# A change to a kernel

A Trainium2 kernel in Tile for eight cores. Each change is traced through the code before it is run; then its result is given, and at the end why.

## The inputs

From the reference program:

~~~python
kernel_name = 'mk_adj_preln_d4_adj_r2_1638ee'
~~~

The reference program's inputs, by name, type and shape, before any split over the cores:

~~~text
x: bfloat16 [3327, 64]
adj: bfloat16 [3327, 3327]
L0_gnn_W1: bfloat16 [64, 64]
L0_gnn_wih1: bfloat16 [192, 64]
L0_gnn_whh1: bfloat16 [192, 64]
L0_gnn_bih1: bfloat16 [192]
L0_gnn_bhh1: bfloat16 [192]
L0_gnn_W2: bfloat16 [64, 64]
L0_gnn_wih2: bfloat16 [192, 64]
L0_gnn_whh2: bfloat16 [192, 64]
L0_gnn_bih2: bfloat16 [192]
L0_gnn_bhh2: bfloat16 [192]
L1_gnn_W: bfloat16 [64, 64]
L1_gnn_att_self: bfloat16 [8, 8]
L1_gnn_att_neigh: bfloat16 [8, 8]
L1_gnn_bias: bfloat16 [8, 8]
L2_gnn_W0: bfloat16 [64, 64]
L2_gnn_b0: bfloat16 [64]
L2_gnn_W1: bfloat16 [64, 64]
L2_gnn_b1: bfloat16 [64]
L2_gnn_W2: bfloat16 [64, 64]
L2_gnn_b2: bfloat16 [64]
L3_gnn_weight: bfloat16 [64, 64]
L3_gnn_bias: bfloat16 [64]
~~~

## The kernel

This version passes the check below.

~~~python
import contextlib
import numpy as np
import ml_dtypes
import concourse.bass as bass
import concourse.tile as tile
from concourse import mybir
from concourse.expressions_rust import smin
F32 = mybir.dt.float32
BF = mybir.dt.bfloat16
U16 = mybir.dt.uint16
U32 = mybir.dt.uint32
I32 = mybir.dt.int32
ALU = mybir.AluOpType
ACTF = mybir.ActivationFunctionType
AX = mybir.AxisListType
ET = mybir.EngineType
N, D = 3327, 64
P, T, RK = 104, 4, 8
ROWS = P * T
HR = ROWS // 2
NT = RK * T
SLOTS = RK * ROWS
BASE = [ROWS * r for r in range(7)] + [N - ROWS]
KC, RM = 4, 32
ZROW = 4096
GAP = 1e-5
EPS = 1e-5
RS_A = 0.375 ** 0.2
RS_MAGIC = float(round(0x5F375A86 + np.log2(RS_A) * 2.0 ** 23))
RS_1 = -10.0 * RS_A ** 2 / 3.0
RS_0 = 5.0 * RS_A ** 4
def input_shard_spec():
    return {}
def _consts():
    i = np.arange(P)
    parts = {}
    cols = []
    def add(name, a):
        full = np.zeros((128, a.shape[1]), np.float32)
        full[: a.shape[0]] = a
        parts[name] = (sum(c.shape[1] for c in cols), a.shape[1])
        cols.append(full)
    later = (i[:, None] > i[None, :]).astype(np.float32)
    add("ident", np.eye(128))
    add("rank1", 128.0 * np.eye(P) - later)
    onehot = np.zeros((P, 63))
    onehot[:, 31] = 1.0
    add("onehot", onehot)
    k = np.arange(128)
    tile_of = np.where(k % 32 < RK, T * (k % 32) + k // 32, -1)
    add("latert", -(tile_of[:, None] > np.arange(NT)[None, :]).astype(np.float32))
    add("prefix", 1.0 - later - np.eye(P))
    add("ones", np.ones((128, 128)))
    add("iota1", np.tile(np.arange(1, RM + 1)[None, :], (P, 1)))
    add("block", (np.arange(64)[:, None] // 8 == np.arange(8)[None, :]).astype(np.float32))
    add("dup", (i[:, None] != P - 1).astype(np.float32))
    pack = np.concatenate(cols, 1).astype(ml_dtypes.bfloat16)
    return pack, parts
def kernel(tc, ins, outs):
    nc = tc.nc
    pid = nc.sync.partition_id()
    base = smin(pid * ROWS, N - ROWS)
    out = outs[0]
    x, adj = ins["x"], ins["adj"]
    pack_np, parts = _consts()
    pack_d = nc.inline_tensor(pack_np, name="cpack")
    feats_d = nc.dram_tensor("feats_d", [ZROW + 1, 72], BF)
    V, A, G, PE, SP = nc.vector, nc.scalar, nc.gpsimd, nc.tensor, nc.sync
    with contextlib.ExitStack() as es:
        cst = es.enter_context(tc.sbuf_pool(name="cst", bufs=1))
        big = es.enter_context(tc.sbuf_pool(name="big", bufs=1))
        wk = es.enter_context(tc.sbuf_pool(name="wk", bufs=2))
        pT = es.enter_context(tc.psum_pool(name="pT", bufs=2))
        pU = es.enter_context(tc.psum_pool(name="pU", bufs=2))
        pG = es.enter_context(tc.psum_pool(name="pG", bufs=2))
        pS = es.enter_context(tc.psum_pool(name="pS", bufs=2))
        ev0 = big.tile([P, RK, T * D], BF, name="ev0")
        evh = {(s, h): big.tile([P, RK, 2 * D], BF, name=f"ev{s}{h}") for s in ("h1", "h3", "ya", "yb", "h4", "x4") for h in range(2)}
        fview = feats_d[0:SLOTS, :].rearrange("(r t p) f -> p r t f", r=RK, t=T, p=P)
        cc = es.enter_context(tc.collective(
            replica_groups=[list(range(RK))],
            shared_outs=[ev0[:]] + [e[:] for e in evh.values()] + [feats_d[:, :]], sems=15))
        es.enter_context(tc.manual_schedule(engines={ET.PE, ET.Activation, ET.DVE, ET.Pool, ET.SP}))
        sem_i = [0]
        def send(dst, src, pat):
            s = cc.sems[sem_i[0]]
            sem_i[0] += 1
            inc = cc.remote_dma_broadcast_einops(dst, src, remote_sem=s, repeat=pat)
            return (s, inc, dst)
        def arrive(tok):
            cc.wait_inc(tok[0], tok[1], acquire=[tok[2]])
        def weave(ga, gb, lag=1):
            for _ in range(lag):
                next(ga, None)
            live = [ga, gb]
            while live:
                for g in list(live):
                    try:
                        next(g)
                    except StopIteration:
                        live.remove(g)
        def with_bg(g, *bs):
            for _ in g:
                for b in bs:
                    next(b, None)
                yield
        def run(g):
            for _ in g:
                pass
        x_loc = cst.tile([P, T, D], BF, name="x_loc")
        cp = cst.tile([128, pack_np.shape[1]], BF, name="cp")
        rows = big.tile([P, T, N + 1], BF, name="rows")
        adj_loc = adj[bass.ds(base, ROWS), :].rearrange("(t p) j -> p t j", p=P)
        r27 = cst.tile([P, T, P], BF, name="r27")
        wg, wihr, whhr, wh = {}, {}, {}, {}
        def load(ap, shape, nm, eng=SP):
            w = cst.tile(shape, BF, name=nm)
            eng.dma_start(out=w[:], in_=ap)
            return w
        def load_gru(l, eng):
            wihr[l] = load(ins[f"L0_gnn_wih{l}"][:, :].rearrange("(g p) f -> p g f", p=64), [64, 3, 64], f"wih{l}", eng)
            whhr[l] = load(ins[f"L0_gnn_whh{l}"][:, :].rearrange("(g p) f -> p g f", p=64), [64, 3, 64], f"whh{l}", eng)
        def load_gru_w(l, eng):
            wg[l] = load(ins[f"L0_gnn_W{l}"][:, :], [64, 64], f"wg{l}", eng)
        def load_gru_b(l, eng):
            bih, bhh = ins[f"L0_gnn_bih{l}"], ins[f"L0_gnn_bhh{l}"]
            eng.dma_start(out=wh[l][64:65, 64:256], in_=bih[:].rearrange("(o d) -> o d", o=1))
            eng.dma_start(out=wh[l][65:66, 64:192], in_=bhh[0:128].rearrange("(o d) -> o d", o=1))
            eng.dma_start(out=wh[l][65:66, 0:64], in_=bhh[128:192].rearrange("(o d) -> o d", o=1))
        A.dma_start(out=cp[:], in_=pack_d[:, :])
        load_gru(1, A)
        SP.dma_start(out=x_loc[:], in_=x[bass.ds(base, ROWS), :].rearrange("(t p) f -> p t f", p=P))
        for t in range(2):
            SP.dma_start(out=rows[:, t, 0:N], in_=adj_loc[:, t, :])
        V.memset(r27[:, :, P - 1:P], 0.0)
        warm = cst.tile([128, 416], BF, name="warm")
        V.memset(warm[:], 0.0)
        zrow = cst.tile([1, 72], BF, name="zrow")
        V.memset(zrow[:], 0.0)
        wact = cst.tile([P, 1], F32, name="wact")
        A.activation(wact[:], warm[0:P, 0:1], ACTF.Tanh)
        for l in (1, 2):
            wh[l] = cst.tile([66, 256], BF, name=f"wh{l}")
            V.memset(wh[l][:], 0.0)
        load_gru_w(1, A)
        load_gru_b(1, A)
        def C(name, k=P):
            o, w = parts[name]
            return cp[0:k, o:o + w]
        ident = C("ident")[:, 0:P]
        id64 = C("ident", 64)[:, 0:64]
        ones1 = C("ones")[0:1, 0:P]
        nbias = cst.tile([P, 1], F32, name="nbias")
        V.memset(nbias[:], -3584.0)
        hTs = [cst.tile([66, HR], BF, name=f"hT{k}") for k in range(2)]
        for k in range(2):
            V.memset(hTs[k][64:66, :], 1.0)
        keys = [big.tile([P, SLOTS, 2], U16, name=f"keys{k}") for k in range(2)]
        for k in range(2):
            V.memset(keys[k][:, 2911:2912, 1], 0)
        def key_iota(k):
            G.iota(keys[k][:, 0:2912, 0], pattern=[[1, 2912]], base=0, channel_multiplier=0)
            G.iota(keys[k][:, 2912:3328, 0], pattern=[[1, 416]], base=2912, channel_multiplier=0)
        key_iota(0)
        key_iota(1)
        def ln_gen(xin, outb, nm, h=2):
            st = wk.tile([P, h, 6], F32, name=f"{nm}_st")
            for t in range(h):
                V.bn_stats(st[:, t, :], xin[:, t, :])
            mv = wk.tile([P, h, 2], F32, name=f"{nm}_mv")
            for t in range(h):
                V.bn_aggr(mv[:, t, :], st[:, t, :])
            yield
            ve = wk.tile([P, h], F32, name=f"{nm}_ve")
            V.tensor_scalar(out=ve[:], in0=mv[:, :, 1], scalar1=EPS, scalar2=None, op0=ALU.add)
            d = wk.tile([P, h, D], F32, name=f"{nm}_d")
            V.tensor_tensor(out=d[:], in0=xin, in1=mv[:, :, 0:1].to_broadcast([P, h, D]), op=ALU.subtract)
            y0 = wk.tile([P, h], F32, name=f"{nm}_y0")
            V.tensor_scalar(out=y0[:].bitcast(I32), in0=ve[:].bitcast(I32), scalar1=-0.5, scalar2=RS_MAGIC,
                            op0=ALU.mult, op1=ALU.add)
            yield
            s = wk.tile([P, h], F32, name=f"{nm}_s")
            V.tensor_tensor(out=s[:], in0=y0[:], in1=y0[:], op=ALU.mult)
            yield
            w = wk.tile([P, h], F32, name=f"{nm}_w")
            V.tensor_tensor(out=w[:], in0=s[:], in1=ve[:], op=ALU.mult)
            yield
            q = wk.tile([P, h], F32, name=f"{nm}_q")
            V.scalar_tensor_tensor(out=q[:], in0=w[:], scalar=RS_1, in1=w[:], op0=ALU.add, op1=ALU.mult)
            yield
            y = wk.tile([P, h], F32, name=f"{nm}_y")
            V.scalar_tensor_tensor(out=y[:], in0=q[:], scalar=RS_0, in1=y0[:], op0=ALU.add, op1=ALU.mult)
            yield
            V.scalar_tensor_tensor(out=outb, in0=d[:], scalar=0.0,
                                   in1=y[:].unsqueeze(2).to_broadcast([P, h, D]), op0=ALU.max, op1=ALU.mult)
        def small(shape, dt=F32):
            return pS.tile(shape, dt, name="small")
        def tps(shape):
            return pT.tile(shape, BF, name="trp")
        def upsum(h):
            return pU.tile([128, HR], F32, name="ups")
        ATILES = [4 * r + t for r in range(RK) for t in (0, 1)]
        BTILES = [4 * r + t for r in range(RK) for t in (2, 3)]
        def hop_mm(ps, H, M, h, tiles, first, last):
            for q, jt in enumerate(tiles):
                hf = q % 2
                PE.matmul(ps[hf * 64:hf * 64 + 64, :], H(jt), M[:, jt, h * HR:(h + 1) * HR],
                          start=first and q < 2, stop=last and q >= len(tiles) - 2, skip_group_check=True)
        def halves(s):
            def H(jt):
                r, t = divmod(jt, T)
                return evh[s, t // 2][:, r, (t % 2) * D:(t % 2 + 1) * D]
            return H
        def hop(H, M, mid=None, fill=None):
            pa, pb = upsum(0), upsum(1)
            hop_mm(pa, H, M, 0, ATILES, True, False)
            hop_mm(pb, H, M, 1, ATILES, True, False)
            hop_mm(pa, H, M, 0, BTILES, False, True)
            ua = usb(0, pa)
            hop_mm(pb, H, M, 1, BTILES[:10], False, False)
            if mid:
                mid(ua)
            hop_mm(pb, H, M, 1, BTILES[10:], False, True)
            ub = usb(1, pb)
            return ua, ub
        def evac(dst, src, eng):
            if eng == 0:
                V.tensor_copy(out=dst, in_=src)
            else:
                A.copy(out=dst, in_=src)
        def tr_local(h, hl, eng=1, early=False):
            ps = pG.tile([64, HR], BF, name="pg") if early else small([64, HR], BF)
            for t in range(2):
                PE.transpose(ps[:, t * P:(t + 1) * P], hl[:, t * D:(t + 1) * D], ident)
            evac(hTs[h][0:64, :], ps[:], eng)
            return hTs[h]
        def usb(h, ps, eng=1):
            u = wk.tile([128, HR], BF, name=f"u_sb{h}")
            evac(u[:], ps[:], eng)
            return u
        h0l = cst.tile([P, T, D], BF, name="h0l")
        g_ln0 = ln_gen(x_loc[:], h0l[:], "ln0", T)
        run(g_ln0)
        V.memset(rows[:, 2, 0:1], 0.0)
        tok0 = send(ev0[:], h0l[:].rearrange("p t f -> p (t f)"), "R p f -> S p R f")
        arrive(tok0)
        for t in range(2, T):
            SP.dma_start(out=rows[:, t, 0:N], in_=adj_loc[:, t, :])
        load_gru(2, SP)
        load_gru_w(2, SP)
        load_gru_b(2, SP)
        wa = load(ins["L1_gnn_W"][:, :], [64, 64], "wa")
        atts = cst.tile([64, 2], BF, name="atts")
        SP.dma_start(out=atts[:, 0:1], in_=ins["L1_gnn_att_self"][:, :].rearrange("h (d o) -> (h d) o", o=1))
        SP.dma_start(out=atts[:, 1:2], in_=ins["L1_gnn_att_neigh"][:, :].rearrange("h (d o) -> (h d) o", o=1))
        wl2 = [load(ins[f"L2_gnn_W{k}"][:, :], [64, 64], f"wl2_{k}") for k in range(3)]
        w3 = cst.tile([128, 64], BF, name="w3")
        SP.dma_start(out=w3[0:64, :], in_=ins["L3_gnn_weight"][:, :])
        SP.dma_start(out=w3[64:128, :], in_=ins["L3_gnn_weight"][:, :])
        brow = cst.tile([1, 5, 64], BF, name="brow")
        SP.dma_start(out=brow[:, 0, :], in_=ins["L1_gnn_bias"][:, :].rearrange("(o h) d -> o (h d)", o=1))
        for k in range(3):
            SP.dma_start(out=brow[:, 1 + k, :], in_=ins[f"L2_gnn_b{k}"][:].rearrange("(o d) -> o d", o=1))
        SP.dma_start(out=brow[:, 4, :], in_=ins["L3_gnn_bias"][:].rearrange("(o d) -> o d", o=1))
        SP.dma_start(out=feats_d[ZROW:ZROW + 1, :], in_=zrow[:])
        def H0(jt):
            r, t = divmod(jt, T)
            return ev0[:, r, t * D:(t + 1) * D]
        Wc, W2s, wTs = {}, [], {}
        def prep_gru(l):
            ps = small([64, 8, 64], BF)
            for g in range(3):
                PE.transpose(ps[:, g, :], wihr[l][:, g, :], id64)
                PE.transpose(ps[:, 3 + g, :], whhr[l][:, g, :], id64)
            for k in range(2):
                PE.transpose(ps[:, 6 + k, :], wg[l][:], id64)
            wT = wk.tile([64, 8, 64], BF, name="wT")
            A.copy(out=wT[:], in_=ps[:])
            A.copy(out=wh[l][0:64, 64:192], in_=wT[:, 3:5, :].rearrange("p g f -> p (g f)"))
            A.copy(out=wh[l][0:64, 0:64], in_=wT[:, 5, :])
            wTs[l] = wT
        def prep_gru_mm(l):
            wT = wTs[l]
            pw = small([128, 192])
            PE.matmul(pw[:], wT[:, 6:8, :].rearrange("p g f -> p (g f)"),
                      wT[:, 0:3, :].rearrange("p g f -> p (g f)"), start=True, stop=True)
            Wc[l] = cst.tile([128, 192], BF, name=f"Wc{l}")
            A.copy(out=Wc[l][:], in_=pw[:])
        W3s = cst.tile([128, 64], BF, name="W3s")
        Wf = cst.tile([64, 80], BF, name="Wf")
        grhs = cst.tile([64, 80], BF, name="grhs")
        def prep_att():
            attf = cst.tile([64, 2], F32, name="attf")
            V.tensor_copy(out=attf[:], in_=atts[:])
            V.tensor_copy(out=grhs[:, 0:64], in_=id64)
            V.tensor_scalar(out=grhs[:, 64:72], in0=C("block", 64), scalar1=attf[:, 1:2], scalar2=None, op0=ALU.mult)
            V.tensor_scalar(out=grhs[:, 72:80], in0=C("block", 64), scalar1=attf[:, 0:1], scalar2=None, op0=ALU.mult)
        def prep_rest():
            for k in range(3):
                ps = small([128, 64], BF)
                for hf in range(2):
                    PE.transpose(ps[hf * 64:hf * 64 + 64, :], wl2[k][:], id64)
                w = cst.tile([128, 64], BF, name=f"W2s{k}")
                A.copy(out=w[:], in_=ps[:])
                W2s.append(w)
            A.mul(W3s[:], w3[:], float(2.0 ** 27))
            ps = small([64, 64], BF)
            PE.transpose(ps[:], wa[:], id64)
            waT = wk.tile([64, 64], BF, name="waT")
            A.copy(out=waT[:], in_=ps[:])
            pw = small([64, 80])
            PE.matmul(pw[:], waT[:], grhs[:], start=True, stop=True)
            A.copy(out=Wf[:], in_=pw[:])
        adjT = big.tile([P, NT, ROWS], BF, name="adjT")
        def copy27(ti, eng):
            evac(r27[:, ti, 0:P - 1], rows[:, ti, 2808:2911], eng)
        def transposes(ti, plan, groups=range(4)):
            for g in groups:
                ps = tps([P, 8, P]) if g % 2 == 0 else small([P, 8, P], BF)
                for q in range(8):
                    r, t = divmod(8 * g + q, T)
                    s = BASE[r] + t * P
                    PE.transpose(ps[:, q, :], r27[:, ti, :] if 8 * g + q == 27 else rows[:, ti, s:s + P], ident)
                evac(adjT[:, 8 * g:8 * g + 8, ti * P:(ti + 1) * P], ps[:], plan[g])
        def dummy(n):
            ps = small([128, 416])
            for _ in range(n):
                PE.matmul(ps[:], warm[:, 0:128], warm[:], start=True, stop=True, skip_group_check=True)
        def hop1(ps, ti):
            o = (ti % 2) * P
            for jt in range(NT):
                hf = jt % 2
                PE.matmul(ps[hf * 64:hf * 64 + 64, o:o + P], H0(jt), adjT[:, jt, ti * P:(ti + 1) * P],
                          start=jt < 2 and ti % 2 == 0, stop=jt >= NT - 2 and ti % 2 == 1, skip_group_check=True)
        Vk = cst.tile([P, T, 8], F32, name="Vk")
        def key_copy(t, eng):
            kt = keys[t % 2]
            if eng is A:
                A.copy(out=kt[:, 0:2911, 1], in_=rows[:, t, 0:2911].bitcast(U16))
                A.copy(out=kt[:, 2912:3328, 1], in_=rows[:, t, 2911:3327].bitcast(U16))
            else:
                eng.tensor_copy(out=kt[:, 0:2911, 1], in_=rows[:, t, 0:2911].bitcast(U16))
                eng.tensor_copy(out=kt[:, 2912:3328, 1], in_=rows[:, t, 2911:3327].bitcast(U16))
        def top(t):
            V.max(out=Vk[:, t, :], in_=keys[t % 2][:].rearrange("p j b -> p (j b)").bitcast(F32))
        def gru_h(l, hT):
            pg = pG.tile([P, 2, 256], F32, name="pg")
            for t in range(2):
                PE.matmul(pg[:, t, :], hT[:, t * P:(t + 1) * P], wh[l][:], start=t == 0, stop=False, skip_group_check=True)
            return pg
        def gru_gen(l, h, u, pg, hl, o):
            for t in range(2):
                PE.matmul(pg[:, t, 64:256], u[:, t * P:(t + 1) * P], Wc[l][:], start=False, stop=t == 1, skip_group_check=True)
            tr = wk.tile([P, 2, D], F32, name=f"tr{h}")
            A.activation(tr[:], pg[:, :, 64:128], ACTF.Tanh, scale=0.5)
            tz = wk.tile([P, 2, D], F32, name=f"tz{h}")
            A.activation(tz[:], pg[:, :, 128:192], ACTF.Tanh, scale=0.5)
            yield
            t1 = wk.tile([P, 2, D], F32, name=f"t1{h}")
            V.scalar_tensor_tensor(out=t1[:], in0=tr[:], scalar=1.0, in1=pg[:, :, 0:64], op0=ALU.add, op1=ALU.mult)
            yield
            t2 = wk.tile([P, 2, D], F32, name=f"t2{h}")
            V.scalar_tensor_tensor(out=t2[:], in0=t1[:], scalar=0.5, in1=pg[:, :, 192:256], op0=ALU.mult, op1=ALU.add)
            n_ = wk.tile([P, 2, D], F32, name=f"n{h}")
            A.activation(n_[:], t2[:], ACTF.Tanh)
            z = wk.tile([P, 2, D], F32, name=f"z{h}")
            G.tensor_scalar(out=z[:], in0=tz[:], scalar1=0.5, scalar2=0.5, op0=ALU.mult, op1=ALU.add)
            om = wk.tile([P, 2, D], F32, name=f"om{h}")
            G.tensor_scalar(out=om[:], in0=tz[:], scalar1=-0.5, scalar2=0.5, op0=ALU.mult, op1=ALU.add)
            zh = wk.tile([P, 2, D], F32, name=f"zh{h}")
            G.tensor_tensor(out=zh[:], in0=z[:], in1=hl.rearrange("p (t f) -> p t f", t=2), op=ALU.mult)
            yield
            c = wk.tile([P, 2, D], F32, name=f"c{h}")
            V.tensor_tensor(out=c[:], in0=om[:], in1=n_[:], op=ALU.mult)
            yield
            V.tensor_tensor(out=o, in0=c[:], in1=zh[:], op=ALU.add)
            yield
        h1l = [cst.tile([P, 2 * D], BF, name=f"h1l{h}") for h in range(2)]
        tokh1 = [None, None]
        def gru1_gen(h, ps, pg):
            o = wk.tile([P, 2, D], F32, name=f"o{h}")
            yield from gru_gen(1, h, ps, pg, h0l[:].rearrange("p t f -> p (t f)")[:, h * 128:(h + 1) * 128], o[:])
            V.tensor_scalar(out=h1l[h][:], in0=o[:].rearrange("p t f -> p (t f)"), scalar1=0.0, scalar2=None, op0=ALU.max)
            tokh1[h] = send(evh["h1", h][:], h1l[h][:], "R p f -> S p R f")
        w3T = big.tile([P, NT, ROWS], BF, name="w3T")
        masked, cnt = set(), []
        def build_m(r):
            if r not in masked:
                masked.add(r)
                V.tensor_scalar(out=w3T[:, 4 * r:4 * r + 4, :], in0=adjT[:, 4 * r:4 * r + 4, :], scalar1=0.0, scalar2=128.0,
                                op0=ALU.not_equal, op1=ALU.mult)
        def count_gen():
            pc = pT.tile([128, ROWS], F32, name="trp")
            for r in range(RK):
                for t in range(T):
                    PE.matmul(pc[32 * t:32 * t + 32, :], C("onehot")[:, 31 - r:63 - r], w3T[:, 4 * r + t, :],
                              start=r == 0, stop=r == RK - 1, skip_group_check=True)
                if r % 2:
                    yield
            cs = cst.tile([128, ROWS], BF, name="cnt")
            A.copy(out=cs[:], in_=pc[:])
            cnt.append(cs)
        def w3_steps():
            for jt in range(NT - 1, -1, -1):
                acc = pT.tile([P, ROWS], F32, name="trp")
                PE.matmul(acc[:], C("latert", 128)[:, jt:jt + 1].to_broadcast([128, P]), cnt[0][:], start=True, stop=False, skip_group_check=True)
                PE.matmul(acc[:], C("rank1"), w3T[:, jt, :], start=False, stop=True, skip_group_check=True)
                dst = w3T[:, jt, :].bitcast(U16)
                if w3_eng[0] == "V" or (w3_eng[0] == "X" and jt % 2 == 0):
                    V.tensor_scalar(out=dst, in0=acc[:], scalar1=-3584.0, scalar2=0.0, op0=ALU.add, op1=ALU.max)
                else:
                    A.activation(dst, acc[:], ACTF.Relu, bias=nbias[:])
                yield
        w3_eng = ["A"]
        w3_it = w3_steps()
        def U(n, eng="A"):
            w3_eng[0] = eng
            for _ in range(n):
                next(w3_it, None)
        dummy(10)
        prep_gru(1)
        dummy(6)
        prep_gru_mm(1)
        dummy(4)
        psA, psB = upsum(0), upsum(1)
        h0f = h0l[:].rearrange("p t f -> p (t f)")
        copy27(0, 0)
        transposes(0, (0, 0, 0, 0), range(2))
        key_copy(0, A)
        hT = [tr_local(h, h0f[:, h * 128:(h + 1) * 128], 0, True) for h in range(2)]
        transposes(0, (0, 0, 0, 0), range(2, 4))
        pg1 = [gru_h(1, hT[h]) for h in range(2)]
        copy27(1, 0)
        transposes(1, (0, 1, 0, 1))
        key_copy(1, G)
        top(0)
        dummy(4)
        hop1(psA, 0)
        hop1(psA, 1)
        copy27(2, 1)
        uA = usb(0, psA)
        transposes(2, (1, 1, 1, 1), range(2))
        gA = gru1_gen(0, uA, pg1[0])
        next(gA)
        copy27(3, 1)
        transposes(2, (1, 1, 1, 1), range(2, 4))
        key_copy(2, G)
        top(1)
        transposes(3, (1, 1, 1, 1), range(2))
        hop1(psB, 2)
        transposes(3, (1, 1, 1, 1), range(2, 4))
        top(2)
        key_copy(3, G)
        hop1(psB, 3)
        uB = usb(1, psB)
        dummy(1)
        gB = gru1_gen(1, uB, pg1[1])
        next(gB)
        prep_gru(2)
        prep_gru_mm(2)
        build_m(7)
        prep_att()
        next(gB)
        next(gA)
        prep_rest()
        def dgen(n):
            while True:
                dummy(n)
                yield
        weave(gA, with_bg(gB, dgen(1)), 0)
        for h in range(2):
            arrive(tokh1[h])
        hT = [tr_local(h, h1l[h][:]) for h in range(2)]
        top(3)
        pg2 = [gru_h(2, hT[h]) for h in range(2)]
        w2T = big.tile([P, NT, ROWS], BF, name="rows")
        def build_w2(g, eng):
            a = adjT[:, 4 * g:4 * g + 4, :]
            if eng is A:
                A.activation(w2T[:, 4 * g:4 * g + 4, :], a, ACTF.Square)
            else:
                V.tensor_tensor(out=w2T[:, 4 * g:4 * g + 4, :], in0=a, in1=a, op=ALU.mult)
        def build_w2p(jt):
            G.tensor_tensor(out=w2T[:, jt, :], in0=adjT[:, jt, :], in1=adjT[:, jt, :], op=ALU.mult)
        x1 = cst.tile([P, T, D], F32, name="x1")
        ah = cst.tile([P, T, 16], BF, name="ah")
        fl = cst.tile([P, T, 72], BF, name="fl")
        tokf = [None, None]
        pfs = [None, None]
        def gru2_gen(h, ps, pg):
            o = wk.tile([P, 2, D], F32, name=f"o{h}")
            sl = slice(2 * h, 2 * h + 2)
            yield from gru_gen(2, h, ps, pg, h1l[h][:], o[:])
            V.scalar_tensor_tensor(out=x1[:, sl, :], in0=o[:], scalar=0.0, in1=x_loc[:, sl, :], op0=ALU.max, op1=ALU.add)
            yield
            h2l = wk.tile([P, 2, D], BF, name=f"h2l{h}")
            yield from ln_gen(x1[:, sl, :], h2l[:], f"ln{h}")
            yield
            hT = tr_local(h, h2l[:].rearrange("p t f -> p (t f)"))
            yield
            pf = small([P, 2, 80])
            for t in range(2):
                PE.matmul(pf[:, t, :], hT[0:64, t * P:(t + 1) * P], Wf[:], start=t == 0, stop=t == 1, skip_group_check=True)
            evac(fl[:, sl, :], pf[:, :, 0:72], h)
            tokf[h] = send(fview[:, :, sl, :], fl[:, sl, :], "R p t f -> S p R t f")
            pfs[h] = pf
        for jt in range(12, 19):
            build_w2p(jt)
        for g in range(3):
            build_w2(g, A)
        dummy(6)
        for r in range(6, -1, -1):
            build_m(r)
        Vb = Vk[:].rearrange("p t k -> p (t k)").bitcast(BF).rearrange("p (t k b) -> p t k b", t=T, b=2)[:, :, :, 1]
        Su = Vk[:].rearrange("p t k -> p (t k)").bitcast(U16).rearrange("p (t k b) -> p t k b", t=T, b=2)[:, :, :, 0]
        gapv = cst.tile([P, T], F32, name="gapv")
        multib = cst.tile([P, T], BF, name="multib")
        I0 = cst.tile([P, T], U32, name="I0")
        hi = cst.tile([P, T, KC], BF, name="hi")
        lo = cst.tile([P, T, KC], BF, name="lo")
        Im = cst.tile([128, 1], U32, name="Im")
        CT = cst.tile([RM, T, P], BF, name="CT")
        Mr = cst.tile([RM, KC], F32, name="Mr")
        Cm = cst.tile([P, T, RM], BF, name="Cm")
        def cand_gen():
            V.tensor_tensor(out=gapv[:], in0=Vb[:, :, 0], in1=Vb[:, :, 1], op=ALU.subtract)
            V.tensor_copy(out=hi[:], in_=Su[:, :, 0:KC])
            yield
            V.tensor_scalar(out=multib[:], in0=gapv[:], scalar1=GAP, scalar2=None, op0=ALU.is_le)
            V.tensor_tensor(out=lo[:], in0=Su[:, :, 0:KC], in1=hi[:], op=ALU.subtract)
            yield
            V.scalar_tensor_tensor(out=I0[:], in0=multib[:], scalar=float(ZROW), in1=Su[:, :, 0], op0=ALU.mult, op1=ALU.max)
            pp = small([P, T])
            for t in range(T):
                PE.matmul(pp[:, t:t + 1], C("prefix"), multib[:, t:t + 1], start=t == 0, stop=False, skip_group_check=True)
                for tp in range(t):
                    PE.matmul(pp[:, t:t + 1], C("ones")[:, 0:P], multib[:, tp:tp + 1], start=False, stop=t == T - 1 and tp == t - 1, skip_group_check=True)
            yield
            yield
            pos1 = wk.tile([P, T], BF, name="pos1")
            V.scalar_tensor_tensor(out=pos1[:], in0=pp[:], scalar=1.0, in1=multib[:], op0=ALU.add, op1=ALU.mult)
            yield
            V.tensor_tensor(out=Cm[:], in0=C("iota1").unsqueeze(1).to_broadcast([P, T, RM]),
                            in1=pos1[:].unsqueeze(2).to_broadcast([P, T, RM]), op=ALU.is_equal)
            yield
            pi = small([128, 1])
            for k in range(KC):
                for t in range(T):
                    sl = pi[k * RM:(k + 1) * RM, :]
                    PE.matmul(sl, Cm[:, t, :], hi[:, t, k:k + 1], start=t == 0, stop=False, skip_group_check=True)
                    PE.matmul(sl, Cm[:, t, :], lo[:, t, k:k + 1], start=False, stop=t == T - 1, skip_group_check=True)
            pc = small([RM, T, P], BF)
            for t in range(T):
                PE.transpose(pc[:, t, :], Cm[:, t, :], ident)
            yield
            yield
            V.tensor_copy(out=Im[:], in_=pi[:])
            A.copy(out=CT[:], in_=pc[:])
            yield
            pv = small([RM, KC])
            for t in range(T):
                PE.matmul(pv[:], Cm[:, t, :], Vb[:, t, 0:KC], start=t == 0, stop=t == T - 1)
            yield
            yield
            V.tensor_scalar(out=Mr[:], in0=pv[:], scalar1=-1.0, scalar2=1e10, op0=ALU.add, op1=ALU.mult)
        def gather(dst, idx):
            G.indirect_dma_start(out=dst, out_offset=None, in_=feats_d[:, :],
                                 in_offset=bass.IndirectOffsetOnAxis(ap=idx, axis=0))
        g0 = cst.tile([P, T, 72], BF, name="g0")
        gm = cst.tile([128, 72], BF, name="gm")
        def bgen(k):
            while True:
                U(1)
                for _ in range(k):
                    yield
        gens = [None, None]
        def mid2(ua):
            gens[0] = gru2_gen(0, ua, pg2[0])
            next(gens[0])
        _, ub = hop(halves("h1"), adjT, mid2)
        def sq_gen():
            for _ in range(4):
                yield
            for jt in range(19, 24):
                build_w2p(jt)
                yield
        def unit_gen():
            yield
            yield
            yield from count_gen()
            for _ in range(2):
                yield
                U(1)
        def few(n, k):
            for _ in range(n):
                U(1)
                for _ in range(k):
                    yield
        cg, sg = cand_gen(), sq_gen()
        weave(gens[0], with_bg(gru2_gen(1, ub, pg2[1]), cg, sg, unit_gen()), 0)
        run(cg)
        run(sg)
        for h in range(2):
            V.tensor_copy(out=ah[:, 2 * h:2 * h + 2, 0:8], in_=pfs[h][:, :, 72:80])
            V.tensor_tensor(out=ah[:, 2 * h:2 * h + 2, 8:16], in0=pfs[h][:, :, 72:80], in1=ah[:, 2 * h:2 * h + 2, 0:8], op=ALU.subtract)
        for h in range(2):
            arrive(tokf[h])
        gather(gm[:], Im[:])
        for t in range(T):
            gather(g0[:, t, :], I0[:, t:t + 1])
        U(1, "V")
        pr = small([RM, 8])
        for t in range(T):
            PE.matmul(pr[:], Cm[:, t, :], ah[:, t, 0:8], start=t == 0, stop=False, skip_group_check=True)
            PE.matmul(pr[:], Cm[:, t, :], ah[:, t, 8:16], start=False, stop=t == T - 1, skip_group_check=True)
        ar = wk.tile([RM, 8], F32, name="ar")
        A.copy(out=ar[:], in_=pr[:])
        U(2, "V")
        build_w2(6, A)
        U(3, "V")
        build_w2(7, A)
        U(2, "V")
        fm = pU.tile([RM, KC, 72], F32, name="ups")
        for k in range(KC):
            PE.matmul(fm[:, k, :], C("ident", 128)[:, k * RM:(k + 1) * RM], gm[:], start=k == 0, stop=k == KC - 1, skip_group_check=True)
        U(1)
        sc = wk.tile([RM, KC, 8], F32, name="sc")
        V.tensor_tensor(out=sc[:], in0=fm[:, :, 64:72], in1=ar[:].unsqueeze(1).to_broadcast([RM, KC, 8]), op=ALU.add)
        s2 = wk.tile([RM, KC, 8], F32, name="s2")
        V.scalar_tensor_tensor(out=s2[:], in0=sc[:], scalar=0.2, in1=sc[:], op0=ALU.mult, op1=ALU.max)
        s3 = wk.tile([RM, KC, 8], F32, name="s3")
        V.tensor_tensor(out=s3[:], in0=s2[:], in1=Mr[:].unsqueeze(2).to_broadcast([RM, KC, 8]), op=ALU.add)
        mx = wk.tile([RM, 8], F32, name="mx")
        V.tensor_reduce(out=mx[:], in_=s3[:].rearrange("r k h -> r h k"), op=ALU.max, axis=AX.X)
        s4 = wk.tile([RM, KC, 8], F32, name="s4")
        V.tensor_tensor(out=s4[:], in0=s3[:], in1=mx[:].unsqueeze(1).to_broadcast([RM, KC, 8]), op=ALU.subtract)
        ex = wk.tile([RM, KC, 8], F32, name="ex")
        A.activation(ex[:], s4[:], ACTF.Exp)
        U(1)
        yk = wk.tile([RM, KC, D], F32, name="yk")
        V.tensor_tensor(out=yk[:].rearrange("r k (h d) -> r k h d", h=8), in0=fm[:, :, 0:64].rearrange("r k (h d) -> r k h d", h=8),
                        in1=ex[:].unsqueeze(3).to_broadcast([RM, KC, 8, 8]), op=ALU.mult)
        zz = wk.tile([RM, 8], F32, name="zz")
        V.tensor_reduce(out=zz[:], in_=ex[:].rearrange("r k h -> r h k"), op=ALU.add, axis=AX.X)
        ys = wk.tile([RM, D], F32, name="ys")
        V.tensor_reduce(out=ys[:], in_=yk[:].rearrange("r k c -> r c k"), op=ALU.add, axis=AX.X)
        rz = wk.tile([RM, 8], F32, name="rz")
        V.reciprocal(rz[:], zz[:])
        yr = wk.tile([RM, D], BF, name="yr")
        V.tensor_tensor(out=yr[:].rearrange("r (h d) -> r h d", h=8), in0=ys[:].rearrange("r (h d) -> r h d", h=8),
                        in1=rz[:].unsqueeze(2).to_broadcast([RM, 8, 8]), op=ALU.mult)
        x2 = cst.tile([P, T, D], F32, name="x2")
        tokh3 = [None, None]
        def gat_gen(h):
            sl = slice(2 * h, 2 * h + 2)
            po = pG.tile([P, 2, 256], F32, name="pg")
            for t in range(2):
                PE.matmul(po[:, t, 0:D], ones1, brow[:, 0, :], start=t == 0, stop=False, skip_group_check=True)
            for t in range(2):
                PE.matmul(po[:, t, 0:D], CT[:, 2 * h + t, :], yr[:], start=False, stop=t == 1, skip_group_check=True)
            y = wk.tile([P, 2, D], F32, name=f"gy{h}")
            V.tensor_tensor(out=y[:], in0=po[:, :, 0:D], in1=g0[:, sl, 0:D], op=ALU.add)
            yield
            V.scalar_tensor_tensor(out=x2[:, sl, :], in0=y[:], scalar=0.0, in1=x1[:, sl, :], op0=ALU.max, op1=ALU.add)
            yield
            h3l = wk.tile([P, 2, D], BF, name=f"h3l{h}")
            yield from ln_gen(x2[:, sl, :], h3l[:], f"ln{h}")
            tokh3[h] = send(evh["h3", h][:], h3l[:].rearrange("p t f -> p (t f)"), "R p f -> S p R f")
        weave(gat_gen(0), with_bg(gat_gen(1), few(9, 1)), 0)
        dummy(3)
        for h in range(2):
            arrive(tokh3[h])
        x3 = cst.tile([P, T, D], F32, name="x3")
        def bias_mm(bias_k):
            po = pG.tile([P, 2, 256], F32, name="pg")
            for t in range(2):
                PE.matmul(po[:, t, 0:D], ones1, brow[:, bias_k, :], start=t == 0, stop=False, skip_group_check=True)
            return po
        def rowmm(po, u, W):
            for t in range(2):
                PE.matmul(po[:, t, 0:D], u[:, t * P:(t + 1) * P], W, start=False, stop=t == 1, skip_group_check=True)
        toks = [None, None]
        def l2_gen(h, po, u, k):
            rowmm(po, u, W2s[k][:])
            yield
            sl = slice(2 * h, 2 * h + 2)
            if k < 2:
                yl = wk.tile([P, 2, D], BF, name=f"yl{h}")
                evac(yl[:], po[:, :, 0:D], h)
                toks[h] = send(evh["ya" if k == 0 else "yb", h][:], yl[:].rearrange("p t f -> p (t f)"), "R p f -> S p R f")
            else:
                V.tensor_tensor(out=x3[:, sl, :], in0=po[:, :, 0:D], in1=x2[:, sl, :], op=ALU.add)
                yield
                h4l = wk.tile([P, 2, D], BF, name=f"h4l{h}")
                yield from ln_gen(x3[:, sl, :], h4l[:], f"ln{h}")
                toks[h] = send(evh["h4", h][:], h4l[:].rearrange("p t f -> p (t f)"), "R p f -> S p R f")
        def start(gen, *a):
            def mid(ua):
                gens[0] = gen(0, pos2[0], ua, *a)
                next(gens[0])
            return mid
        for k in range(3):
            pos2 = [bias_mm(1 + k) for _ in range(2)]
            _, ub = hop(halves(("h3", "ya", "yb")[k]), w2T, start(l2_gen, k))
            if k < 2:
                U(1)
            weave(gens[0], with_bg(l2_gen(1, pos2[1], ub, k), few(9, 1)) if k == 2 else l2_gen(1, pos2[1], ub, k), 1)
            for h in range(2):
                arrive(toks[h])
            if k < 2:
                U(1, "V")
            dummy(3)
        U(32, "X")
        def l3_gen(h, po, u):
            rowmm(po, u, W3s[:])
            yield
            sl = slice(2 * h, 2 * h + 2)
            x4 = wk.tile([P, 2, D], BF, name=f"x4{h}")
            V.tensor_tensor(out=x4[:], in0=po[:, :, 0:D], in1=x3[:, sl, :], op=ALU.add)
            toks[h] = send(evh["x4", h][:], x4[:].rearrange("p t f -> p (t f)"), "R p f -> S p R f")
        pos2 = [bias_mm(4) for _ in range(2)]
        _, ub = hop(halves("h4"), w3T, start(l3_gen))
        weave(gens[0], l3_gen(1, pos2[1], ub), 1)
        for h in range(2):
            arrive(toks[h])
            E = evh["x4", h]
            ob = out[0:2912, :].rearrange("(r t p) f -> p r t f", r=7, t=T)
            for t in range(2):
                (SP if t == 0 else A).dma_start(out=ob[:, :, 2 * h + t, :], in_=E[:, 0:7, t * D:(t + 1) * D])
            o7 = N - ROWS + 2 * h * P
            if h == 0:
                SP.dma_start(out=out[o7 + 1:o7 + P, :], in_=E[1:P, 7, 0:D])
                A.dma_start(out=out[o7 + P:o7 + 2 * P, :], in_=E[:, 7, D:2 * D])
            else:
                SP.dma_start(out=out[o7:o7 + 2 * P, :].rearrange("(t p) f -> p t f", t=2), in_=E[:, 7, :].rearrange("p (t f) -> p t f", t=2))
~~~

## The check

Each version is built for the chip and then run in the instruction-level simulator with its race detector on. The run must end, and the outputs must be finite and agree with the reference within bounds. A version can fail by a data race, a semaphore race, a deadlock, NaN or inf, wrong values, a read of memory that it has not written, or a refusal by the build. The simulator fills memory that was never written with NaN and refuses most reads of bytes that still belong to an earlier tile. Tile gives a tile its slot at its first write; tiles of one tag take their slots in the order in which the code first writes them, while other ready work may be reordered; a deadlock over slots is found when the kernel is built. The race detector takes semaphore waits and drains, with what follows from them, as order. Queue order serves between TensorE's matmuls and transposes, except in the row-tile case below; on another engine it does not order a compute instruction's write after an earlier compute instruction's read, whatever the distance. It also counts as data races, when nothing orders them, two engines on one PSUM bank and 32-partition quadrant, reads included; two matmuls from different row tiles of one tiling mode into one bank and quadrant; and two Pool instructions in which different Q7 cores both read or both write the same 16 partitions, the cores being counted from each operand's start partition. A wait on an engine's compute instruction covers its earlier compute instructions. Most reads of SBUF or PSUM bytes last written under another tensor's name are refused, padding included.

## Change 1, to the kernel above

~~~diff
--- before.py
+++ after.py
@@ -522,6 +522,8 @@
         CT = cst.tile([RM, T, P], BF, name="CT")
         Mr = cst.tile([RM, KC], F32, name="Mr")
         Cm = cst.tile([P, T, RM], BF, name="Cm")
+        crowd = cst.tile([P, T + 1], BF, name="crowd")
+        flag = cst.tile([1, 1], I32, name="flag")
         def cand_gen():
             V.tensor_tensor(out=gapv[:], in0=Vb[:, :, 0], in1=Vb[:, :, 1], op=ALU.subtract)
             V.tensor_copy(out=hi[:], in_=Su[:, :, 0:KC])
@@ -563,9 +565,102 @@
             yield
             yield
             V.tensor_scalar(out=Mr[:], in0=pv[:], scalar1=-1.0, scalar2=1e10, op0=ALU.add, op1=ALU.mult)
+        def flag_gen():
+            d5 = wk.tile([P, T], F32, name="d5")
+            V.tensor_tensor(out=d5[:], in0=Vb[:, :, 0], in1=Vb[:, :, KC], op=ALU.subtract)
+            V.memset(crowd[:, T:T + 1], 0.0)
+            yield
+            V.tensor_tensor(out=d5[:], in0=d5[:], in1=Vb[:, :, 0], op=ALU.min)
+            sqf = wk.tile([64, 16], F32, name="sqf")
+            V.tensor_tensor(out=sqf[:], in0=Wf[:, 64:80], in1=Wf[:, 64:80], op=ALU.mult)
+            yield
+            V.tensor_scalar(out=crowd[:, 0:T], in0=d5[:], scalar1=GAP, scalar2=64.0, op0=ALU.is_le, op1=ALU.mult)
+            fro = wk.tile([64, 1], F32, name="fro")
+            V.tensor_reduce(out=fro[:], in_=sqf[:], op=ALU.add, axis=AX.X)
+            yield
+            V.tensor_scalar(out=crowd[0:64, T:T + 1], in0=fro[:], scalar1=1e4, scalar2=64.0, op0=ALU.is_gt, op1=ALU.mult)
+            yield
+            pn = small([1, 1])
+            for t in range(T + 1):
+                PE.matmul(pn[:], C("ones")[:, 0:1], crowd[:, t:t + 1], start=t == 0, stop=False, skip_group_check=True)
+            for t in range(T):
+                PE.matmul(pn[:], C("ones")[:, 0:1], multib[:, t:t + 1], start=False, stop=t == T - 1, skip_group_check=True)
+            yield
+            yield
+            V.tensor_scalar(out=flag[:], in0=pn[:], scalar1=RM + 0.5, scalar2=None, op0=ALU.is_gt)
         def gather(dst, idx):
             G.indirect_dma_start(out=dst, out_offset=None, in_=feats_d[:, :],
                                  in_offset=bass.IndirectOffsetOnAxis(ap=idx, axis=0))
+        def split3(src, n, nm):
+            parts3 = big.tile([P, 3, n], BF, name=f"{nm}_p3")
+            for k in range(3):
+                V.tensor_copy(out=parts3[:, k, :], in_=src)
+                V.tensor_tensor(out=src, in0=src, in1=parts3[:, k, :], op=ALU.subtract)
+            return parts3
+        def dense_attention():
+            kt = [big.tile([P, 2 * SLOTS], BF, name=f"keys{k}") for k in range(2)]
+            both = kt[0][:].bitcast(F32).rearrange("p (a t i) -> p a t i", a=2, t=T)
+            sb, mb = both[:, 0], both[:, 1]
+            eb = kt[1][:, 0:1664].rearrange("p (t i) -> p t i", t=T)
+            fb = kt[1][:, 1664:3968].rearrange("p (r t f) -> p r t f", r=RK, t=T)
+            a_bc = kt[1][:, 3968:4800].bitcast(F32)
+            mx_ = kt[1][:, 4800:5632].bitcast(F32)
+            m_bc = kt[1][:, 5632:6464].bitcast(F32)
+            for r in range(RK):
+                SP.dma_start(out=fb[:, r], in_=feats_d[r * ROWS:(r + 1) * ROWS, :].rearrange("(t p) f -> p t f", p=P))
+            dupf = wk.tile([P, 1], F32, name="dupf")
+            V.tensor_scalar(out=dupf[:], in0=C("dup"), scalar1=-1.0, scalar2=1e30, op0=ALU.add, op1=ALU.mult)
+            bcol = big.tile([P, RK, T, 8], F32, name="bcol")
+            V.tensor_copy(out=bcol[:], in_=fb[:, :, :, 64:72])
+            V.memset(CT[:], 0.0)
+            def scores(r, h):
+                V.tensor_scalar(out=mb, in0=adjT[:, 4 * r:4 * r + 4, :], scalar1=-1.0, scalar2=1e10, op0=ALU.add, op1=ALU.mult)
+                if r == 6:
+                    V.tensor_scalar(out=mb[:, 3, :], in0=mb[:, 3, :], scalar1=dupf[:], scalar2=None, op0=ALU.add)
+                for t in range(T):
+                    V.tensor_scalar(out=sb[:, t, :], in0=a_bc, scalar1=bcol[:, r, t, h:h + 1], scalar2=None, op0=ALU.add)
+                V.scalar_tensor_tensor(out=sb, in0=sb, scalar=0.2, in1=sb, op0=ALU.mult, op1=ALU.max)
+                V.tensor_tensor(out=sb, in0=sb, in1=mb, op=ALU.add)
+            def spread(cols, n):
+                ps = pU.tile([P, T, P], F32, name="ups")
+                for t in range(T):
+                    for k in range(n):
+                        dg = wk.tile([P, P], BF, name="dg")
+                        V.tensor_tensor(out=dg[:], in0=ident, in1=cols[:, t, k:k + 1].to_broadcast([P, P]), op=ALU.mult)
+                        PE.matmul(ps[:, t, :], C("ones")[:, 0:P], dg[:], start=t == 0 and k == 0, stop=t == T - 1 and k == n - 1, skip_group_check=True)
+                return ps
+            for h in range(8):
+                pa = spread(ah[:].rearrange("p t (k h) -> p t k h", k=2)[:, :, :, h], 2)
+                V.tensor_copy(out=a_bc, in_=pa[:].rearrange("p t i -> p (t i)"))
+                V.memset(mx_, -3e38)
+                for r in range(RK):
+                    scores(r, h)
+                    for t in range(T):
+                        V.tensor_tensor(out=mx_, in0=mx_, in1=sb[:, t, :], op=ALU.max)
+                p3 = split3(mx_, ROWS, "mxs")
+                pm = pU.tile([P, T, P], F32, name="ups")
+                for t in range(T):
+                    for k in range(3):
+                        PE.matmul(pm[:, t, :], p3[:, k, t * P:(t + 1) * P], ident, start=t == 0 and k == 0, stop=t == T - 1 and k == 2, skip_group_check=True)
+                rm = wk.tile([P, T], F32, name="rm")
+                V.tensor_reduce(out=rm[:], in_=pm[:], op=ALU.max, axis=AX.X)
+                m3 = split3(rm[:], T, "rms")
+                pb = spread(m3[:].rearrange("p k t -> p t k"), 3)
+                V.tensor_copy(out=m_bc, in_=pb[:].rearrange("p t i -> p (t i)"))
+                po = pU.tile([P, T, 16], F32, name="ups")
+                for r in range(RK):
+                    scores(r, h)
+                    V.tensor_tensor(out=sb, in0=sb, in1=m_bc.unsqueeze(1).to_broadcast([P, T, ROWS]), op=ALU.subtract)
+                    A.activation(eb, sb, ACTF.Exp)
+                    for tj in range(T):
+                        for t in range(T):
+                            first, last = r == 0 and tj == 0 and t == 0, r == RK - 1 and tj == T - 1 and t == T - 1
+                            e = eb[:, tj, t * P:(t + 1) * P]
+                            PE.matmul(po[:, t, 0:8], e, fb[:, r, tj, 8 * h:8 * h + 8], start=first, stop=False, skip_group_check=True)
+                            PE.matmul(po[:, t, 8:9], e, C("ones")[:, 0:1], start=False, stop=last, skip_group_check=True)
+                rs = wk.tile([P, T, 1], F32, name="rs")
+                V.reciprocal(rs[:], po[:, :, 8:9])
+                V.tensor_tensor(out=g0[:, :, 8 * h:8 * h + 8], in0=po[:, :, 0:8], in1=rs[:].to_broadcast([P, T, 8]), op=ALU.mult)
         g0 = cst.tile([P, T, 72], BF, name="g0")
         gm = cst.tile([128, 72], BF, name="gm")
         def bgen(k):
@@ -596,9 +691,11 @@
                 U(1)
                 for _ in range(k):
                     yield
-        cg, sg = cand_gen(), sq_gen()
-        weave(gens[0], with_bg(gru2_gen(1, ub, pg2[1]), cg, sg, unit_gen()), 0)
+        cg, sg, fg = cand_gen(), sq_gen(), flag_gen()
+        next(fg)
+        weave(gens[0], with_bg(gru2_gen(1, ub, pg2[1]), cg, fg, sg, unit_gen()), 0)
         run(cg)
+        run(fg)
         run(sg)
         for h in range(2):
             V.tensor_copy(out=ah[:, 2 * h:2 * h + 2, 0:8], in_=pfs[h][:, :, 72:80])
@@ -608,6 +705,8 @@
         gather(gm[:], Im[:])
         for t in range(T):
             gather(g0[:, t, :], I0[:, t:t + 1])
+        with tc.If(nc.values_load(flag[0:1, 0:1], min_val=0, max_val=1) > 0):
+            dense_attention()
         U(1, "V")
         pr = small([RM, 8])
         for t in range(T):
~~~

### Trace

1. The diff, hunk by hunk.
 - Hunk 1 adds `crowd` [104, 5] BF and `flag` [1, 1] I32 in `cst`.
 - Hunk 2 adds `flag_gen` (wk tags `d5`, `sqf`, `fro`; one `small` PSUM tile `pn`), `split3` (big tags `mxs_p3`, `rms_p3`) and `dense_attention` (new tiles under tags `keys0` and `keys1`, `bcol`, wk tags `dupf`, `dg`, `rm`, `rs`, four `ups` tiles per head, writes to `CT` and `g0`).
 - Hunk 3 steps `fg` once before the weave, then inside it, then runs it out.
 - Hunk 4 wraps `dense_attention()` in `tc.If` on `flag`, after the gathers.

2. Does `pn` upset the two slots of tag `small`? In `gru2_gen`, `gru_gen` yields 5 times, then come one yield, six in `ln_gen`, one after it and one after `tr_local`. So segment 14 does `tr_local` and segment 15 does `pf`. `gens[0]` has run segment 1 in `mid2`, so round n runs its segment n+1, segment n of half 1, segment n of `cg` and segment n+1 of `fg`.
 - `cg`: `pp` is written in round 3 and read by `pos1` in round 5; `pi` and `pc` are written in round 7 and read in round 9; `pv` is written in round 10 and read in round 12.
 - `fg`: segment 1 before the weave; `min` and `sqf` in round 1; `crowd[:, 0:T]` and `fro` in round 2; `crowd[0:64, T:T + 1]` in round 3; `pn` written in round 4; `flag` in round 6.
 - Order of first writes: pp, pn, pi, pc, pv, tr(0) in round 13, pf(0) and tr(1) in round 14, pf(1) in round 15.

3. Slots by hand: pp in a, pn in b, pi in a (pp read in round 5), pc in b (pn read in round 6), pv in a, tr(0) in b, pf(0) in a (pv read in round 12), tr(1) in b, pf(1) in b after the evacuation by A. The dangerous case would be `pn` written after both `pf` tiles, which are held until the `ah` copies. It is written ten rounds before the first. Both `ah` reads precede `pr`, and `dense_attention` takes no `small` tile. There is no slot cycle.

4. Are the inputs of `flag_gen` written in time? `Vb` views `Vk`, whose last part is written by `top(3)` before the second hop. `Vb[:, :, KC]` is index 4 of 8, in range. `Wf` is written by `A.copy(out=Wf[:], in_=pw[:])` in `prep_rest`. `multib` is written in `cg` round 2, and `pn` reads it in round 4. `crowd` has column 4 zeroed on all 104 partitions, columns 0 to 3 written in round 2, then column 4 rewritten on partitions 0 to 63. All five columns are defined.

5. The accumulation in `pn`: nine matmuls with K=104, M=1, N=1, `start` on the first only and `stop` on the ninth. The Trainium skill's PSUM page says the first clears the bank's bits on its quadrant and the rest add to the set column. No other group is open in that bank, because the slot belongs to `pn`. The flag is an `is_gt` result, 0 or 1, matching `min_val=0, max_val=1`.

6. Which branch runs? A row with five near-equal maxima, or a maximum of at most 1e-5, adds 64 and sets the flag; more than 32 `multib` rows set it too. Those are the cases the passing candidate path with KC=4 and RM=32 cannot represent. That path matches the reference on these inputs, so `flag` is probably 0. The drawn values are not printed, so the dense path must also be legal and sensible.

7. Views in `dense_attention`: each new `keys` tile is 6656 bf16, 13312 bytes, the same as [3328, 2] U16. `both` is 3328 fp32 = 2·4·416. In `keys1`: `eb` 0 to 1664, `fb` 1664 to 3968 (2304 = 8·4·72), `a_bc` to 4800, `mx_` to 5632, `m_bc` to 6464. The fp32 views start at bytes 7936, 9600 and 11264, multiples of 4. The old keys' last reader is `top(3)`, earlier. Are any bytes read before being written under the new tiles? `fb` comes by DMA, `a_bc` by copy, `mx_` by memset, `sb` and `mb` in `scores`, `m_bc` by copy, `eb` by the Exp. Each write comes first.

8. Matmuls there. In `spread`, ones [104, 104] times the diagonal `dg` puts column i's value in every partition; the start at t=0, k=0 clears the bits once and later columns overwrite, then add. `pm` multiplies three bf16 parts by `ident`, giving a transpose whose reduction over the last axis is [104, 4]. `po` has `start` on r=tj=t=0 only and `stop=last` on the final denominator; columns 0:8 and 8:9 are disjoint. [P, 4, 104] fp32 is 1664 bytes, within one bank. Per head the `ups` order is pa, pm, pb, po, at most two alive, each read before the tile two later is written. The last head's `po` is read by `g0` before `fm` takes its turn.

9. Engine rules: no Pool instruction touches PSUM here. No VectorE instruction has two PSUM tensors: the `g0` product takes `po` and `rs`, the latter in SBUF. Two-input VectorE operands all start at partition 0. `dupf` uses `C("dup")`, already in the constants; its zero row 103 with r=6, t=3 is slot 2911, the row that rank 7 repeats. The masking is right. Head slices 8h:8h+8 and score columns `64:72` match `fl`, and `CT` zeroed removes the candidate term, so the dense value in `g0` stands alone.

10. Order around the If: the loads of `feats_d` follow `arrive(tokf[h])`. The gathers write `g0` and the dense path writes it again; Tile tracks write after write on the tile. `flag` is written by VectorE and loaded for the branch, also a tracked dependency. The conditional is a discrete unit in Tile, and skipping it leaves the following code with its normal dependencies. How the load reaches each engine under manual scheduling is not printed.

11. Space: big was about 135168 bytes, wk about 40000, cst about 20000, near 195000 in all. Additions are 2496 + 24 + 1024 in big, about 700 in wk and a few bytes in cst, near 4300. The total is about 199500 against roughly 212992, more than 5 KiB free. PSUM gains no tag and stays at eight banks.

12. Weighing: no race, cycle or unwritten read follows from the printed lines. The riskiest new access is `pn` in the shared `small` tag, closed by its round 4 write and round 6 read ahead of `pi`, `pc` and both `pf`. The remaining doubt is the conditional inside the manual schedule, where nothing printed shows a fault. The forecast is a pass.

Verdict before the run: it passes the check (chance of passing: 80 in 100).

### Result

The version passed the check.

## Why change 1 passed

A near version deadlocked:

~~~text
concourse.bass_interp.DeadlockException: Deadlock detected!
Tile mxs_r_1258 (needed by I-1259, InstTensorTensor from kernel.py::601) is waiting for a slot of tag 'mxs_r' (without tag= or offset=, a tile's tag is its name) of pool 'big' (bufs=1); all of that tag's slots are held by mxs_r_1255.
If the tiles on a line above must be live at the same time, raise bufs= for their tag or give some of them another tag.
Core 0, ins I-1260, InstTensorCopy from kernel.py::598 deadlocked waiting for instruction I-1259, InstTensorTensor from kernel.py::601 to complete in instruction I-1260
[cut]
~~~

From that version to this one:

~~~diff
--- before.py
+++ after.py
@@ -594,11 +594,7 @@
         def split3(src, n, nm):
             parts3 = big.tile([P, 3, n], BF, name=f"{nm}_p3")
-            rest = src
             for k in range(3):
-                V.tensor_copy(out=parts3[:, k, :], in_=rest)
-                if k < 2:
-                    r_ = big.tile([P, n], F32, name=f"{nm}_r")
-                    V.tensor_tensor(out=r_[:], in0=rest, in1=parts3[:, k, :], op=ALU.subtract)
-                    rest = r_[:]
+                V.tensor_copy(out=parts3[:, k, :], in_=src)
+                V.tensor_tensor(out=src, in0=src, in1=parts3[:, k, :], op=ALU.subtract)
             return parts3
         def dense_attention():
~~~

The place that could most easily break is `split3`, which peels a value into three bf16 parts and needs a running remainder. Here the remainder stays in the caller's buffer: `V.tensor_tensor(out=src, in0=src, in1=parts3[:, k, :], op=ALU.subtract)`. No tile is taken for the remainder, so it needs no slot.

The near version allocated `r_ = big.tile([P, n], F32, name=f"{nm}_r")` for k = 0 and k = 1. Both tiles share one tag in `big`, which has bufs=1. The second subtraction writes the second `r_` while reading `rest`, which is the first `r_`. The slot cannot be freed before that instruction reads it, and the instruction cannot run before it gets the slot. The message says this: the `mxs_r` tile needed by the InstTensorTensor waits for the slot held by `mxs_r_1255`. The deciding rule, one slot per tag at bufs=1, comes from the code and the message.

Overwriting `src` is safe: `mx_` gets `V.memset(mx_, -3e38)` at the next head, and after `m3 = split3(rm[:], T, "rms")` nothing reads `rm`. Exact alias of output and first input keeps each element's read with its own write. `parts3` itself has one live tile per tag, last read within the same head: `mxs_p3` by the matmuls into `pm`, `rms_p3` by the VectorE products that build `dg`.

On a chip. No chip run of this version is shown, and a pass in the simulator leaves that open.

The trace in hindsight. The forecast was right, but step 12 put the risk in `pn`; no step examined the remainder inside `split3`, the place where the near version deadlocked. Step 8 touched it only as "three bf16 parts", and its `ups` count (pa, pm, pb, po, at most two alive) does hold. Step 3's `small` order also holds.

Step 11's "about 700 in wk" leaves out the padding of the slots: the seven new tags hold 328 bytes of data per slot, 656 in two slots, of which `dg` is 416. Step 6 left out the third way to set the flag, a row of `Wf[:, 64:80]` whose squares sum above 1e4. It guessed that `flag` is 0; the result does not show which branch ran, so the dense arithmetic in the simulator stays open (not run separately). The build doubt about the conditional in step 10 is settled by the pass.

To carry over. When a loop carries a value from one tile to the next under a single tag, check that bufs covers the old and new tile being live in the same instruction, or that the update is done in place in a buffer nobody needs afterwards.
